# A change to a kernel

A Trainium2 kernel in raw Bass. Each change is traced through the code before it is run; then its result is given, and at the end why.

## The inputs

From the reference program:

~~~python
kernel_name = 'mk_recurrent_d2_jaxref_r8_e56ce1'
~~~

The reference program's inputs, by name, type and shape:

~~~text
L0_attn_x: float32 [4, 512, 128]
L0_attn_Wq: float32 [128, 128]
L0_attn_Wk: float32 [128, 128]
L0_attn_Wv: float32 [128, 128]
L0_attn_Wo: float32 [128, 128]
L0_attn_bo: float32 [128]
L0_attn_lambda_q1: float32 [8]
L0_attn_lambda_k1: float32 [8]
L0_attn_lambda_q2: float32 [8]
L0_attn_lambda_k2: float32 [8]
L0_attn_delta_gain: float32 [8]
L0_attn_cos_head_delta: float32 [8]
L0_attn_cos_logit_scale_raw: float32 []
L0_attn_subln_weight: float32 [16]
L0_ffn_Wqkv: float32 [384, 128]
L0_ffn_bqkv: float32 [384]
L0_ffn_Wo: float32 [128, 128]
L0_ffn_bo: float32 [128]
L0_ffn_g1: float32 [128]
L0_ffn_be1: float32 [128]
L0_ffn_g2: float32 [128]
L0_ffn_be2: float32 [128]
L0_ffn_Wg: float32 [8, 128]
L0_ffn_W1: float32 [8, 128, 512]
L0_ffn_b1: float32 [8, 512]
L0_ffn_W2: float32 [8, 512, 128]
L0_ffn_b2: float32 [8, 128]
L1_attn_in_proj_w: float32 [4, 512, 128]
L1_attn_conv_w: float32 [4, 256, 4]
L1_attn_conv_b: float32 [4, 256]
L1_attn_x_proj_w: float32 [4, 40, 256]
L1_attn_dt_proj_w: float32 [4, 256, 8]
L1_attn_dt_proj_b: float32 [4, 256]
L1_attn_A_log: float32 [4, 256, 16]
L1_attn_D: float32 [4, 256]
L1_attn_out_proj_w: float32 [4, 128, 256]
L1_ffn_router_w: float32 [8, 128]
L1_ffn_rg: float32 [8, 128, 512]
L1_ffn_ru: float32 [8, 128, 512]
L1_ffn_rd: float32 [8, 512, 128]
L1_ffn_sg: float32 [128, 1024]
L1_ffn_su: float32 [128, 1024]
L1_ffn_sd: float32 [1024, 128]
~~~

## The kernel

This version passes the check below. Parts that the changes do not touch are left out, as marked.

~~~python
import concourse.bass as bass
from concourse import mybir
from contextlib import ExitStack
fp32 = mybir.dt.float32
bf16 = mybir.dt.bfloat16
u32 = mybir.dt.uint32
ALU = mybir.AluOpType
ACT = mybir.ActivationFunctionType
AX = mybir.AxisListType
P = 128
B, N, D = 4, 512, 128
T = B * N
# ... lines 13 to 17 left out
    def __init__(self, engine, semaphore, start=0):
        self.engine, self.semaphore, self.done = engine, semaphore, start
    def __call__(self, instruction, then=None):
# ... lines 21 to 32 left out
def build_stages(nc, A, out):
    keep = ExitStack()
    with keep:
        def sb(stack, name, shape, dtype=fp32):
            return stack.enter_context(nc.sbuf_tensor(name, shape, dtype))
# ... lines 38 to 56 left out
        with keep0:
# ... lines 58 to 90 left out
            with st1:
# ... lines 92 to 137 left out
                with nc.Block() as block:
# ... lines 139 to 321 left out
                    def _(pool):
# ... lines 323 to 356 left out
                        for v in range(16):
                            weigh_values(v)
                            if v in (4, 6, 9, 12):
                                take_low_q((4, 6, 9, 12).index(v))
                    @block.scalar
                    def _(act):
# ... lines 363 to 390 left out
                        def norm_y(b):
                            act.wait_ge(s_yf, b + 1)
                            for t in range(4 * b, 4 * b + 4):
                                last = nc.scalar.activation(Y1[:, t, :], Y1[:, t, :], ACT.Identity, bias=off[:, t:t + 1], scale=rstd[:, t:t + 1])
# ... lines 395 to 544 left out
            with st2:
# ... lines 546 to 580 left out
                sem = lambda name: st2.enter_context(nc.semaphore(name))
# ... lines 582 to 597 left out
                with nc.Block() as block:
                    @block.sync
                    def _(sp):
# ... lines 601 to 626 left out
                        def turn(q, more):
                            for k in range(PER):
                                if more or k + AHEAD < PER:
# ... lines 630 to 634 left out
                                if k in (4, 5) and more:
# ... lines 636 to 645 left out
                    def _(pool):
# ... lines 647 to 682 left out
                        def turn(q, more):
                            for k in range(PER):
                                if k == PER // 2 and more:
                                    next_head(q, 0)
                                if more or k + AHEAD < PER:
                                    pool.wait_ge(s_dn, blk(q, k + 1))
                                    gather_weights(q, q * PER + (k + AHEAD), k % 2, k + AHEAD)
                            if more:
# ... lines 691 to 695 left out
                    def _(pe):
# ... lines 697 to 738 left out
                        def weigh(q, u, pair):
# ... lines 740 to 744 left out
                            for m in range(2):
                                for s in range(2):
                                    j = 2 * s + m
                                    mb = 2 * pair + m
                                    last = nc.tensor.matmul(bank_pv[32 * j:32 * j + 32, :], vh[i][:, 4 * b + mb, :], ex[:, u % 2, mb, s, :],
                                                            start=(pair == 0), stop=(pair == 1), tile_position=(0, 32 * j), skip_group_check=True)
# ... lines 751 to 937 left out
            with st3:
# ... lines 939 to 955 left out
                sem = lambda name: st3.enter_context(nc.semaphore(name))
# ... lines 957 to 963 left out
                with nc.Block() as block:
# ... lines 965 to 983 left out
                    def _(act):
                        def normed(b, dst, src, r, o, turn):
                            act.wait_ge(s_fac, 4 * turn + b + 1)
                            for t in range(4 * b, 4 * b + 4):
                                last = nc.scalar.activation(dst[:, t, :], src[:, t, :], ACT.Identity, bias=o[:, t:t + 1], scale=r[:, t:t + 1])
# ... lines 989 to 1100 left out
        with st4:
# ... lines 1102 to 1145 left out
            sem = lambda name: st4.enter_context(nc.semaphore(name))
# ... lines 1147 to 1157 left out
            with nc.Block() as block:
                @block.sync
                def _(sp):
# ... lines 1161 to 1198 left out
                    def turn(q, more):
                        for i in range(2):
                            if more:
# ... lines 1202 to 1260 left out
                def _(pe):
                    for s in (s_gu, s_od, s_tp, s_gu8, s_ed):
                        pe.sem_inc(s, LEAD)
                    mm = nc.tensor.matmul
                    pe.wait_ge(s_wr, 16 * 2)
                    for t in range(NT):
                        last = mm(r_bank[:, NE * t:NE * t + NE], XT[:, t // 4, P * (t % 4):P * (t % 4) + P], w_r[:, :], start=True, stop=True)
                    last.then_inc(s_lg4, 1)
                    pe.wait_ge(s_w4, 16 * 3)
                    def shared(c, fs):
                        for f in fs:
                            pe.wait_ge(s_hd, at(c, 8, f - 1))
                            mm(g_bank[f % 2][:, :], w_sg[:, P * f:P * f + P], XT[:, bass.ds(c, 1), :], start=True, stop=True)
                            mm(u_bank[f % 2][:, :], w_su[:, P * f:P * f + P], XT[:, bass.ds(c, 1), :], start=True, stop=True).then_inc(s_gu, 1)
                    def shared_down(c):
                        pe.wait_ge(s_hd, at(c, 8, 8))
                        pe.wait_ge(s_oc, at(c, 1, 0))
                        for t in range(4):
                            for f in range(8):
                                last = mm(o_bank[:, t, :], hid[:, 0, f, P * t:P * t + P], w_sd[:, f, :], start=(f == 0), stop=(f == 7))
# ... lines 1281 to 1284 left out
                    mm(x_bank[:, 0:P], below[:, :], sel[:, :, :].rearrange("p t e -> p (t e)"), start=True, stop=False)
                    mm(x_bank[:, 0:P], ones[:, :], cum[0][:, 0:NT, :].rearrange("p t e -> p (t e)"), start=False, stop=True).then_inc(s_rk, 1)
# ... lines 1287 to 1302 left out
                    def gate_up(q, i, f):
# ... lines 1304 to 1307 left out
                        mm(g_bank[f % 2][:, 0:CAP], w_rg[i][:, P * f:P * f + P], xgT[:, i, :], start=True, stop=True)
                        mm(u_bank[f % 2][:, 0:CAP], w_ru[i][:, P * f:P * f + P], xgT[:, i, :], start=True, stop=True).then_inc(s_gu8, 1)
                    def experts(q, more):
                        for i in range(2):
# ... lines 1312 to 1315 left out
                            elif more:
# ... lines 1317 to 1321 left out
                            elif more:
# ... lines 1323 to 1325 left out
                            for k in range(3):
                                r = min(P, CAP - P * k)
                                for f in range(4):
                                    last = mm(e_bank[0:r, k, :], hid[:, i, f, P * k:P * k + r], w_rd[i][:, f, :], start=(f == 0), stop=(f == 3))
# ... lines 1330 to 1336 left out
                def _(act):
# ... lines 1338 to 1367 left out
                    def experts(q, more):
                        for i in range(2):
# ... lines 1370 to 1373 left out
                            elif more:
# ... lines 1375 to 1379 left out
                            elif more:
# ... lines 1381 to 1453 left out
                        link(TT(cand[:, :, :], oh[i][:, :, :], kept[:, :, :], ALU.mult))
                        link(nc.vector.tensor_reduce(cols[:, 8 + i, :], cand[:, :, :], AX.X, ALU.add))
                    link(TT(share[:, :, :], cols[:, 3:5, :], cols[:, 8:10, :], ALU.mult))
                    dve.wait_ge(s_id, 32)
                    link(nc.vector.tensor_scalar(home[:, :], starts[:, :], lane[:, 0:1], None, ALU.add))
                    link(nc.vector.tensor_scalar(XR[:, :, D], home[:, :], -1.0, TOP, ALU.mult, ALU.add))
                    link(nc.vector.tensor_copy(XR[:, :, D + 1], share[:, 0, :]), s_rows)
                    with dve.Fori(1, 4) as c:
                        for f in range(8):
                            hidden(c, f)
                    with dve.Fori(0, 4) as q:
                        for i in range(2):
                            n = lambda per, k: at(q, 2 * per, i * per + k)
                            def take_homes():
                                dve.wait_ge(s_xg[i], q * 48 + 48)
                                dve.wait_ge(s_home, n(1, -1))
                                nc.vector.tensor_copy(part_of[:, i, :], xg[i][:, :, D + 1])
                                nc.vector.tensor_scalar(to_f[:, i, :], xg[i][:, :, D], -1.0, TOP, ALU.mult, ALU.add).then_inc(s_turned4, 1)
                                dve.wait_ge(s_turned4, q * 2 + (i + 1))
                                nc.vector.tensor_copy(to_u[i][:, :], to_f[:, i, :]).then_inc(s_to, 1)
                            for f in range(4):
                                if f == 2:
                                    take_homes()
                                dve.wait_ge(s_si8, n(4, f + 1))
                                if f == 0:
                                    dve.wait_ge(s_ed, n(1, -1))
                                TT(hid[:, i, f, 0:CAP], sil[:, f % 2, 0:CAP], u_bank[f % 2][:, 0:CAP], ALU.mult).then_inc(s_hd8, 1)
        keepx.close()
        st5 = ExitStack()
        with st5:
            UN = 32
            DR, HR, MR, GROUPS = 8, 8, 12, 4
            y_bank = [st5.enter_context(nc.psum_tensor(f"y_bank{i}", [P, 512], fp32)) for i in range(2)]
            dbx = [st5.enter_context(nc.psum_tensor(f"dbx{i}", [P, 512], fp32)) for i in range(3)]
            slots = st5.enter_context(nc.psum_tensor("slots", [P, 3, 512], fp32))
            slot = [slots[:, i, :] for i in range(3)]
            x_slot = [slot[1], slot[0]]
# ... lines 1491 to 1497 stand in the diff
            d_all = sb(st5, "d_all", [P, 4, 2])
            d_cur = sb(st5, "d_cur", [P, 2])
            d_diag = eo4[:, 0, 0:2, :]
            a_all = sb(st5, "a_all", [P, 4, UN])
            a_cur = sb(st5, "a_cur", [P, UN])
            fold = sb(st5, "fold_sb", [P, 32])
            dtr = sb(st5, "dtr", [P, 2, 8, 512])
            scaled = sb(st5, "scaled", [P, 3, 4, 8, 4, 32])
            Cc = sb(st5, "Cc", [P, 4, 512])
            BT = sb(st5, "BT", [P, 2, 4, 16])
            xc = sb(st5, "xc", [P, 2, 2, 512])
            du = sb(st5, "du", [P, 2, 512])
# ... lines 1510 to 1516 stand in the diff
            spread = hcm[:, MR - 1, :].rearrange("p (j c) -> p j c", c=P)
            back = dtr[:, 1, :, :].rearrange("p (i a) (t d) -> p i (a t) d", i=2, d=D)
            sem = lambda name: st5.enter_context(nc.semaphore(name))
            s_cst, s_wpre, s_wpost, s_wz, s_zero = map(sem, ("consts5", "pre_weights", "post_weights", "z_weights", "w_dt_cleared"))
            s_xi, s_z, s_xp, s_btp, s_dtp, s_dup, s_op = map(sem, ("xi_in_psum", "z_in_psum", "xproj_in_psum", "bT_in_psum", "dt_in_psum", "duT_in_psum", "out_in_psum"))
            s_xc, s_zs, s_dbc, s_dut, s_bt, s_ab, s_ln, s_out = map(sem, ("xc_ready", "zs_ready", "dbc_ready", "duT_ready", "bT_ready", "abs_and_exp_ready", "softplus_log", "x_of_layer"))
            s_ac, s_dd = map(sem, ("a_negated_and_of_layer", "d_diag_ready"))
            s_dt, s_dtc, s_dun, s_yv = map(sem, ("dt_in_psum_ready", "dt_copied", "du_ready", "yv_ready"))
            s_k = [sem(f"scaled_by_b{k}") for k in range(GROUPS)]
            s_bx, s_dec, s_sc, s_hc, s_ys, s_fm = map(sem, ("dbx_in_psum", "decay_ready", "scan_done", "hc_ready", "y_started", "hcm_folded"))
            s_bst, s_dst, s_cb = sem("bc_stored"), sem("dt_stored"), [sem(f"c_spread{k}") for k in range(GROUPS)]
            s_dtr = [sem(f"dt_spread{i}") for i in range(2)]
            s_gz, s_fin, s_turn, s_dsp, s_dcp = map(sem, ("ones_ready5", "mixture_steps", "turns_taken", "first_dt_spread", "first_dtr_ready"))
            s_gath = sem("shares_loaded")
            s_g6, s_t6, s_r6, s_x6 = map(sem, ("gate_ready", "s_by_token", "x_steps", "x_loaded"))
            s_o6 = sem("out_stored")
            x_last = dtr[:, 0, 0:4, :].rearrange("p a (t d) -> p (a t) d", d=D)
            turn_slot = (1, 0, 1, 0)
            units = [(p // 8, p % 8) for p in range(UN)]
            buffer_of = lambda l, n, k: (4 * (4 * l + n) + k) % 3
            ring_of = lambda l, b, p: (UN * (4 * l + b) + p) % MR
            at = lambda l, n, per, k: l * (4 * per) + (per * n + k)
            by_parity = lambda l, n, per: l * (2 * per) + per * (n // 2 + 1)
            def wait(engine, semaphore, value):
                if not (isinstance(value, int) and value <= 0):
                    engine.wait_ge(semaphore, value)
            bank_of = [p % 3 for p in range(6)] + [0, 1] + [p % 3 for p in range(24)]
            freed_by = lambda p: max([q for q in range(p) if bank_of[q] == bank_of[p]] + [q - UN for q in range(UN) if bank_of[q] == bank_of[p]])
            first = lambda l, b: isinstance(l, int) and l == 0 and b == 0
            layer = lambda l, n: l + 1 if n >= 4 else l
            more = lambda l, n: not (l == 3 and n >= 4)
            hc_after = [p // 2 * 2 + 2 for p in range(UN)]
            with nc.Block() as block:
                @block.sync
                def _(sp):
                    def turn(semaphore, value):
                        if not (isinstance(value, int) and value <= 0):
# ... lines 1554 to 1559 left out
                    def load_pre(l):
# ... lines 1561 to 1563 left out
                        for r, columns in ((0, slice(0, P)), (64, slice(P, 2 * P))):
                            sp.dma_start(w_dt[r:r + 8, columns], one(A["w_dt"])[:, :, columns].rearrange("o p e -> p (o e)")).then_inc(s_wpre, 16)
                        for r, h in ((40, 0), (72, 1)):
                            sp.dma_start(w_dt[r:r + 1, P * h:P * h + P].rearrange("o (h p) -> o h p", p=P), one(A["pre_cols"])[:, :, 2 + h:3 + h].rearrange("o p h -> o h p"), allow_slow_non_contiguous=True).then_inc(s_wpre, 16)
# ... lines 1568 to 1570 left out
                    def store_bc(l, n):
                        turn(s_dbc, at(l, n, 1, 1))
                        sp.dma_start(bc_dram[n % 2], dbc[8:40, :]).then_inc(s_bst, 16)
# ... lines 1574 to 1589 left out
                    def step(l, b):
# ... lines 1591 to 1593 left out
                        if not more(l, b + 1):
# ... lines 1595 to 1604 left out
                        if b == 2 and l < 3:
                            turn(s_dtp, at(l, 3, 2, 2))
# ... lines 1607 to 1644 left out
                def _(pool):
                    nc.gpsimd.memset(w_dt[:, :], 0.0).then_inc(s_zero, 1)
# ... lines 1647 to 1652 left out
                    def scale_by_b(l, n, k, x):
                        j, kk = x % 4, x // 4
                        if x % 8 == 0:
                            wait(pool, s_bx, at(l, n - 1, UN, 8 * k + 16))
                            pool.wait_ge(s_bt, at(l, n, 1, 1))
                            pool.wait_ge(s_dut, at(l, n, 1, 1))
                        nc.gpsimd.tensor_scalar(scaled[:, buffer_of(l, n, k), kk, :, j, :], duT[:, n % 2, kk, :].rearrange("p (g c) -> p g c", c=32),
                                                BT[:, n % 2, kk, 4 * k + j:4 * k + j + 1], 1.0, ALU.mult, ALU.mult).then_inc(s_k[k], 1)
# ... lines 1661 to 1671 left out
                    def step(l, b):
                        for p in range(1, UN, 2):
                            weigh(l, b, p)
                            if first(l, b) and p in (1, 3):
                                for x in range(4 * p - 4, 4 * p + 4):
                                    scale_by_b(l, b, 1, x)
                            elif first(l, b) and p in (5, 7):
                                for x in range(2 * p - 10, 2 * p - 6):
                                    scale_by_b(l, b, 2, x)
                            elif p in own_scales and not first(l, b):
                                k, some = own_scales[p]
                                for x in some:
                                    scale_by_b(l, b, k, x)
                            if p >= 23 and more(l, b + 1):
                                k, some = (1, (p - 23, p - 22)) if p < 31 else (2, (0, 1))
                                for x in some:
                                    scale_by_b(l, b + 1, k, x)
                    pool.wait_ge(s_bt, 1)
                    pool.wait_ge(s_dut, 1)
                    for x in range(10, 16):
                        scale_by_b(0, 0, 0, x)
# ... lines 1693 to 1698 left out
                def _(pe):
                    mm = nc.tensor.matmul
                    def xi(l, n, h, taps, dst=x_slot):
                        if taps[0] == 0:
                            if h == 1:
                                if layer(l, n) == 0:
                                    pe.wait_ge(s_wc, 16)
                                else:
                                    pe.wait_ge(s_win, 128 + 16 * layer(l, n))
                                if n >= 4:
                                    pe.wait_ge(s_out, at(l, n - 4, 1, 1))
                                else:
                                    wait(pe, s_out, at(l, n, 1, 1) - 4)
                                if dst is x_slot and not first(l, n):
                                    wait(pe, s_dtc, at(l, n - 1, 1, 2))
                            elif dst is x_slot:
                                wait(pe, s_dut, at(l, n, 1, 0))
                                wait(pe, s_k[0], at(l, n, 16, -8))
                        for d in taps:
                            last = mm(dst[h][:, d:512], w_tap[:, 3 - d, P * h:P * h + P], XT[:, n % 4, 0:512 - d], start=(d == 0), stop=(d == 3))
                        if taps[-1] == 3:
                            last.then_inc(s_xi, 1)
                    def z(l, n, h):
                        wait(pe, s_wz, layer(l, n) * 16)
                        pe.wait_ge(s_dut, at(l, n, 1, 1))
                        if h == 1:
                            pe.wait_ge(s_k[0], at(l, n, 16, 16))
                            wait(pe, s_out, at(l, n, 1, -1))
                        elif not first(l, n) and more(l, n + 1):
                            pe.wait_ge(s_xc, at(l, n + 1, 2, 1))
                        e = 256 + P * h
                        mm(slot[2 * h][:, :], w_in[:, e:e + P], XT[:, n % 4, :], start=True, stop=True).then_inc(s_z, 1)
                    def x_proj(l, n, h):
                        if h == 0:
                            if not first(l, n):
                                pe.wait_ge(s_zs, at(l, n - 1, 1, 1))
                            pe.wait_ge(s_xc, at(l, n, 2, 2))
                            pe.wait_ge(s_wpre, layer(l, n) * 112 + 112)
                        last = mm(slot[2][0:73, :], w_xp[:, h, :], xc[:, n % 2, h, :], start=(h == 0), stop=(h == 1))
                        if h == 1:
                            last.then_inc(s_xp, 1)
                    def turn_b(l, n):
                        pe.wait_ge(s_dbc, at(l, n, 1, 1))
                        for kk in range(4):
                            last = nc.tensor.transpose(slot[2][:, 40 * kk:40 * kk + 40], dbc[0:40, P * kk:P * kk + P], ident[0:40, 0:40])
                        last.then_inc(s_btp, 1)
# ... lines 1745 to 1751 stand in the diff
                            wait(pe, s_out, at(l, n - 1, 1, 0))
                        else:
                            pe.wait_ge(s_dtc, at(l, n, 1, 2))
                        pe.wait_ge(s_dun, at(l, n, 2, 2))
                        for q in range(4):
                            kk = 2 * i + q // 2
                            last = nc.tensor.transpose(slot[1 + i][:, P * q:P * q + P], du[:, q % 2, P * kk:P * kk + P], ident[:, :])
                        last.then_inc(s_dup, 1)
                    def out_proj(l, b, h):
                        if h == 0:
                            if more(l, b + 2):
                                pe.wait_ge(s_bt, at(l, b, 1, 3))
                            elif b == 2:
                                pe.wait_ge(s_zs, at(l, 3, 1, 1))
                            wait(pe, s_out, at(l, b, 1, 0))
                            pe.wait_ge(s_yv, at(l, b, 2, 2))
                            pe.wait_ge(s_wpost, l * 16 + (0 if b < 0 else 16))
                        last = mm(slot[2][:, :], w_out[:, h, :], zs[:, b % 2, h, :], start=(h == 0), stop=(h == 1))
                        if h == 1:
                            last.then_inc(s_op, 1)
                    def input_of(l, b, p):
                        k, g = units[p]
                        if g == 0:
                            pe.wait_ge(s_k[k], at(l, b, 16, 16))
                        if first(l, b) and p == 0:
                            pe.wait_ge(s_dcp, 8)
                        wait(pe, s_sc, at(l, b, UN, freed_by(p) + 1))
                        for kk in range(4):
                            last = nc.tensor.transpose(dbx[bank_of[p]][:, P * kk:P * kk + P], scaled[:, buffer_of(l, b, k), kk, g, :, :].rearrange("p j c -> p (j c)"), ident[:, :])
                        last.then_inc(s_bx, 1)
                    def start_y(l, b, h):
                        if h == 0:
                            pe.wait_ge(s_dd, l * 2 + 2)
                        wait(pe, s_yv, at(l, b, 2, h - 1))
                        for q in range(4):
                            c = slice(32 * q, 32 * q + 32)
                            last = mm(y_bank[h][c, :], d_diag[:, h, c], xc[:, b % 2, h, :], start=True, stop=False, tile_position=(0, 32 * q), skip_group_check=True)
                        last.then_inc(s_ys, 1)
                    def fold_quad(l, b, k, h):
                        p = 8 * k + 4 * h
                        pe.wait_ge(s_hc, at(l, b, UN, p + 4))
                        for q in range(4):
                            last = mm(y_bank[h][32 * q:32 * q + 32, :], fold[:, :], hcm[:, ring_of(l, b, p + q), :], start=False, stop=(k == 3), tile_position=(0, 32 * q), skip_group_check=True)
                        last.then_inc(s_fm, 1)
                    def step(l, b):
                        n = b + 1
                        for v in range(UN):
                            input_of(l, b, v)
                            if first(l, b) and v == 2:
                                xi(0, 1, 0, (2, 3), y_bank)
                                for h in (1, 0):
                                    z(0, 0, h)
                            late = 2 if first(l, b) else 0
                            if more(l, n):
                                if v == (3 if late else 0):
                                    for h in range(2):
                                        x_proj(l, n, h)
                                if v == 4 + late:
                                    dt_proj(l, n)
                                if v == (8 if late else 6):
                                    turn_b(l, n)
                                if v in (16, 18):
                                    turn_du(l, n, (v - 16) // 2)
                                if v == 29:
# ... lines 1816 to 1825 stand in the diff
                                if v == 6:
                                    fold_quad(l, b - 1, 3, 1)
                                if v in (11, 12):
                                    out_proj(l, b - 1, v - 11)
                            if v in (9, 10):
                                start_y(l, b, v - 9)
                            if v == 12:
                                fold_quad(l, b, 0, 0)
                            if v == 14:
                                fold_quad(l, b, 0, 1)
                            if v == 18:
                                fold_quad(l, b, 1, 0)
                            if v == 22:
                                fold_quad(l, b, 1, 1)
                            if v == 25:
                                fold_quad(l, b, 2, 0)
                            if v == 30:
                                fold_quad(l, b, 2, 1)
                            if l == 3 and b == 3 and v in (3, 6, 24):
                                turn_out((3, 6, 24).index(v))
                    def turn_out(b):
                        pe.wait_ge(s_out, at(3, b, 1, 1))
                        if b < 2:
                            pe.wait_ge(s_zs, at(3, 3, 1, 1))
                        else:
                            pe.wait_ge(s_r6, 2 * b - 3)
                        for t in range(4):
                            last = nc.tensor.transpose(slot[turn_slot[b]][:, P * t:P * t + P], XT[:, b, P * t:P * t + P], ident[:, :])
                        last.then_inc(s_t6, 1)
                    every = (0, 1, 2, 3)
                    for h in (1, 0):
                        xi(0, 0, h, every)
                    for h in range(2):
                        x_proj(0, 0, h)
                    turn_b(0, 0)
                    dt_proj(0, 0)
                    xi(0, 1, 1, every, y_bank)
                    xi(0, 1, 0, (0, 1), y_bank)
                    for h in range(2):
                        turn_du(0, 0, h)
                    pe.wait_ge(s_cst, 64)
                    for g in range(8):
                        pe.wait_ge(s_dtc, g // 4 + 1)
                        wait(pe, s_dcp, g - 2)
                        mm(dbx[g % 3][:, :], spread[:, g % 4, :], dt[:, g // 4, :], start=True, stop=True).then_inc(s_dsp, 1)
                    for b in range(4):
                        step(0, b)
                    for l in range(1, 4):
                        for b in range(4):
                            step(l, b)
                    fold_quad(3, 3, 3, 0)
                    fold_quad(3, 3, 3, 1)
                    for h in range(2):
                        out_proj(3, 3, h)
                    turn_out(3)
                @block.scalar
                def _(act):
                    def silu_xi(l, n, src=x_slot):
                        act.wait_ge(s_wpre, layer(l, n) * 112 + 112)
                        wait(act, s_ys, at(l, n - 1, 2, 0))
                        for h in (1, 0):
                            act.wait_ge(s_xi, at(l, n, 2, 2 - h))
                            nc.scalar.activation(xc[:, n % 2, h, :], src[h][:, :], ACT.Silu, bias=pre_cols[:, h:h + 1]).then_inc(s_xc, 1)
                    def silu_z(l, b):
                        wait(act, s_op, at(l, b, 1, -1))
                        act.wait_ge(s_z, at(l, b, 2, 2))
                        nc.scalar.activation(zs[:, b % 2, :, :], slots[:, 0:3:2, :], ACT.Silu).then_inc(s_zs, 1)
                    def copy_dbc(l, n):
# ... lines 1894 to 1900 stand in the diff
                        nc.scalar.activation(duT[:, n % 2, :, :].rearrange("p k c -> p (k c)"), slots[:, 1:3, :].rearrange("p i c -> p (i c)"), ACT.Copy).then_inc(s_dut, 1)
                    def copy_bt(l, n):
                        wait(act, s_k[2], at(l, n - 1, 16, 0))
                        act.wait_ge(s_btp, at(l, n, 1, 1))
                        nc.scalar.activation(BT[:, n % 2, :, :], slot[2][:, 0:160].rearrange("p (k c) -> p k c", c=40)[:, :, 8:24], ACT.Copy).then_inc(s_bt, 1)
                    def abs_dt(l, n):
                        wait(act, s_dst, at(l, n - 1, 16, 0))
                        act.wait_ge(s_dtp, at(l, n, 2, 2))
                        nc.scalar.activation(dt[:, :, :], slots[:, 0:2, :], ACT.Abs).then_inc(s_ab, 1)
                    def copy_dt(l, n):
                        act.wait_ge(s_dun, at(l, n, 2, 2))
                        nc.scalar.activation(dt[:, :, :], slots[:, 0:2, :], ACT.Copy).then_inc(s_dtc, 1)
                    def copy_first_dt(h):
                        act.wait_ge(s_dun, h + 1)
                        nc.scalar.activation(dt[:, h, :], slot[h][:, :], ACT.Copy).then_inc(s_dtc, 1)
                    def exp_dt(l, n):
                        act.wait_ge(s_ab, at(l, n, 2, 1))
                        nc.scalar.activation(dt[:, :, :], dt[:, :, :], ACT.Exp, scale=-1.0).then_inc(s_ab, 1)
                    def log_dt(l, n):
                        act.wait_ge(s_ab, at(l, n, 2, 2))
                        nc.scalar.activation(dt[:, :, :], dt[:, :, :], ACT.Ln, bias=1.0).then_inc(s_ln, 1)
                    def copy_out(l, b):
                        act.wait_ge(s_op, at(l, b, 1, 1))
                        nc.scalar.activation(XT[:, b % 4, :], slot[2][:, :], ACT.Copy).then_inc(s_out, 1)
                    def scale_by_b(l, n, k, x):
                        j, kk = x % 4, x // 4
                        if x % 8 == 0:
                            wait(act, s_bx, at(l, n - 1, UN, 8 * k + 16))
                            act.wait_ge(s_bt, at(l, n, 1, 1))
                            act.wait_ge(s_dut, at(l, n, 1, 1))
                        nc.scalar.activation(scaled[:, buffer_of(l, n, k), kk, :, j, :], duT[:, n % 2, kk, :].rearrange("p (g c) -> p g c", c=32),
                                             ACT.Copy, scale=BT[:, n % 2, kk, 4 * k + j:4 * k + j + 1]).then_inc(s_k[k], 1)
                    def d_of_layer(l):
                        wait(act, s_ys, at(l, 0, 2, 0))
                        nc.scalar.activation(d_cur[:, :], d_all[:, bass.ds(l, 1), :].rearrange("p l h -> p (l h)"), ACT.Copy).then_inc(s_ac, 1)
                        act.wait_ge(s_ac, l * 2 + 4)
# ... lines 1937 to 1942 left out
                    def decay(l, b, p):
                        k, g = units[p]
                        if first(l, b):
                            act.wait_ge(s_dcp, g + 1)
                        elif p == 0:
                            act.wait_ge(s_dtr[b % 2], by_parity(l, b, 64) - 64 * (1 - b % 2))
                        wait(act, s_sc, at(l, b, UN, p - DR + 1))
                        nc.scalar.activation(dec[:, p % DR, :], dtr[:, b % 2, g, :], ACT.Exp, scale=a_cur[:, 4 * g + k:4 * g + k + 1]).then_inc(s_dec, 1)
                    def step(l, b):
                        n = b + 1
                        if b == 0 and not first(l, b):
                            a_of_layer(l)
                        for w in range(UN):
                            decay(l, b, w)
                            if w == 1 and not first(l, b):
                                if more(l, n):
                                    silu_xi(l, n)
                                silu_z(l, b)
                                act.preload_act_table_set("natural_log_exp_and_others")
                            if w == 5 and first(l, b):
                                silu_xi(0, 1, y_bank)
                                silu_z(0, 0)
                                act.wait_ge(s_fin, 4)
                                nc.scalar.activation(GATE[:, :, :], GATE[:, :, :], ACT.Silu).then_inc(s_g6, 1)
                                act.preload_act_table_set("natural_log_exp_and_others")
                            if b == 0 and w == 6:
                                d_of_layer(l)
                            if more(l, n):
                                if w == (6 if first(l, b) else 3):
                                    copy_dbc(l, n)
                                if w == (9 if first(l, b) else 7):
                                    copy_bt(l, n)
                                if w == 8:
                                    abs_dt(l, n)
                                if w == 9:
                                    exp_dt(l, n)
                                if w == 10:
                                    log_dt(l, n)
                                if w == 15:
                                    copy_dt(l, n)
                                if w == 21:
                                    copy_dut(l, n)
                                if w >= 28:
                                    scale_by_b(l, n, 1, w - 20)
                            if w == 16 and not first(l, b):
                                copy_out(l, b - 1)
                            if w in (2, 4) and not first(l, b):
                                for x in (w + 10, w + 11):
                                    scale_by_b(l, b, 1, x)
                            if w in own_scales:
                                k, x = own_scales[w]
                                scale_by_b(l, b, k, x)
                                scale_by_b(l, b, k, x + 1)
                    own_scales = {5: (2, 8), 6: (2, 10), 11: (2, 12), 12: (2, 14), 13: (3, 0), 14: (3, 2), 16: (3, 4), 17: (3, 6), 19: (3, 8), 20: (3, 10), 22: (3, 12), 23: (3, 14)}
                    silu_xi(0, 0)
                    act.preload_act_table_set("natural_log_exp_and_others")
                    copy_dbc(0, 0)
                    copy_bt(0, 0)
                    abs_dt(0, 0)
                    exp_dt(0, 0)
                    log_dt(0, 0)
                    for h in range(2):
                        copy_first_dt(h)
                    act.wait_ge(s_cst, 64)
                    flat = a_all[:, :, :].rearrange("p l u -> p (l u)")
                    nc.scalar.activation(flat, flat, ACT.Exp).then_inc(s_ac, 1)
                    act.wait_ge(s_ac, 1)
                    nc.scalar.activation(flat, flat, ACT.Copy, scale=-1.0).then_inc(s_ac, 1)
                    act.wait_ge(s_ac, 2)
                    a_of_layer(0)
                    copy_dut(0, 0)
                    for x in range(10):
                        scale_by_b(0, 0, 0, x)
                    for b in range(4):
                        step(0, b)
                    for l in range(1, 4):
                        for b in range(4):
                            step(l, b)
                    copy_out(3, 3)
# ... lines 2022 to 2027 stand in the diff
                            dve.wait_ge(s_ln, at(l, n, 1, 1))
                        nc.vector.scalar_tensor_tensor(slot[h][:, :], slot[h][:, :], 0.0, dt[:, h, :], ALU.max, ALU.add).then_inc(s_dt, 1)
                    def make_du(l, n, h):
                        wait(dve, s_dup, at(l, n, 2, 0))
                        dve.wait_ge(s_dt, at(l, n, 2, h + 1))
                        dve.wait_ge(s_xc, at(l, n, 2, 2))
                        TT(du[:, h, :], slot[h][:, :], xc[:, n % 2, h, :], ALU.mult).then_inc(s_dun, 1)
                    def gate_y(l, b, h):
                        if h == 0:
                            dve.wait_ge(s_fm, at(l, b, 8, 8))
                            dve.wait_ge(s_zs, at(l, b, 1, 1))
                        TT(zs[:, b % 2, h, :], y_bank[h][:, :], zs[:, b % 2, h, :], ALU.mult).then_inc(s_yv, 1)
                    def mix(i, h):
                        dve.wait_ge(s_gath, 64)
                        if i == 1:
                            dve.wait_ge(s_fin, h + 1)
                        TT(GATE[:, 8 * h:8 * h + 8, :], GATE[:, 8 * h:8 * h + 8, :], back[:, i, 8 * h:8 * h + 8, :], ALU.add).then_inc(s_fin, 1)
                    def scale_by_b(l, n, kk):
# ... lines 2046 to 2052 stand in the diff
                           BT[:, n % 2, kk, 0:4].unsqueeze(1).unsqueeze(3).broadcast_to([P, 8, 4, 32]), ALU.mult).then_inc(s_k[0], 4)
                    def scan(l, b, p):
                        k, g = units[p]
                        dve.wait_ge(s_dec, at(l, b, UN, p + 1))
                        dve.wait_ge(s_bx, at(l, b, UN, p + 1))
                        wait(dve, s_hc, at(l, b, UN, hc_after[p - HR] if p >= HR else hc_after[p - HR + UN] - UN))
                        nc.vector.tensor_tensor_scan(hs[:, p % HR, :], dec[:, p % DR, :], dbx[bank_of[p]][:, :], 0.0, ALU.mult, ALU.add).then_inc(s_sc, 1)
                    def step(l, b):
# ... lines 2061 to 2068 stand in the diff
                                gate_out((9, 14, 29).index(u))
                            if u in (9, 10) and more(l, n):
                                make_dt(l, n, u - 9)
                            if u in (10, 11) and more(l, n):
                                make_du(l, n, u - 10)
                    def gate_out(b):
                        tl = slice(4 * b, 4 * b + 4)
                        dve.wait_ge(s_t6, b + 1)
                        dve.wait_ge(s_g6, 1)
                        TT(GATE[:, tl, :], slot[turn_slot[b]].rearrange("p (t d) -> p t d", d=D), GATE[:, tl, :], ALU.mult).then_inc(s_r6, 1)
                        dve.wait_ge(s_r6, 2 * b + 1)
                        dve.wait_ge(s_x6, 16)
                        TT(x_last[:, tl, :], x_last[:, tl, :], GATE[:, tl, :], ALU.add).then_inc(s_r6, 1)
                    for h in range(2):
                        make_dt(0, 0, h)
                        make_du(0, 0, h)
                    for i in range(2):
                        for h in range(2):
                            mix(i, h)
                    for g in range(8):
                        dve.wait_ge(s_dsp, g + 1)
                        nc.vector.tensor_copy(dtr[:, 0, g, :], dbx[g % 3][:, :]).then_inc(s_dcp, 1)
                    for b in range(4):
                        step(0, b)
                    for l in range(1, 4):
                        for b in range(4):
                            step(l, b)
                    for h in range(2):
                        gate_y(3, 3, h)
                    gate_out(3)
def laid_out(i):
    import numpy as np
    f = lambda name: np.asarray(i[name])
    row = lambda name: np.ascontiguousarray(f(name).reshape(-1))
    t2 = lambda a: np.ascontiguousarray(np.swapaxes(a, -1, -2))
    L = 4
    wrap = lambda a, n=1: np.concatenate([a, a[:n]], 0)
    part = np.arange(128)
    spread = np.stack([(np.arange(128)[:, None] == 32 * j + part[None] % 32) for j in range(4)], 1).astype(np.float32)
    a = {
# ... lines 2109 to 2122 left out
        "w_dt": wrap(t2(f("L1_attn_dt_proj_w"))),
# ... lines 2124 to 2146 left out
~~~

## The check

Each version is built for the chip and then run in the instruction-level simulator with its race detector on. The run must end, and the outputs must be finite and agree with the reference within bounds. A version can fail by a data race, a semaphore race, a deadlock, NaN or inf, wrong values, a read of memory that it has not written, or a refusal by the build. The simulator fills memory that was never written with NaN and refuses most reads of bytes that still belong to an earlier tile.

## Change 1, to the kernel above

~~~diff
--- before.py
+++ after.py
@@ -1491,7 +1491,7 @@
             dt_dram = nc.dram_tensor("dt_turn", [2, 256, 512], fp32).ap()
             bc_dram = nc.dram_tensor("bc_turn", [2, 32, 512], fp32).ap()
             w_xp = sb(st5, "w_xp", [P, 2, 73])
-            w_dt = sb(st5, "w_dt", [73, 256])
+            w_dt = sb(st5, "w_dt", [P, 256])
             one_row = sb(st5, "one_row", [73, 1])
             pre_cols = sb(st5, "pre_cols", [P, 4])
             w_out = sb(st5, "w_out", [P, 2, D])
@@ -1510,7 +1510,7 @@
             zs = sb(st5, "zs", [P, 2, 2, 512])
             dt = sb(st5, "dt", [P, 2, 512])
             duT = sb(st5, "duT", [P, 2, 4, 256])
-            dbc = sb(st5, "dbc", [73, 512])
+            dbc = sb(st5, "dbc", [P, 512])
             dec = sb(st5, "decay", [P, DR, 512])
             hs = sb(st5, "hs", [P, HR, 512])
             hcm = sb(st5, "hcm", [P, MR, 512])
@@ -1745,7 +1745,7 @@
                     def dt_proj(l, n):
                         pe.wait_ge(s_dbc, at(l, n, 1, 1))
                         mm(slot[0][:, :], w_dt[0:64, 0:P], dbc[0:64, :], start=True, stop=True, tile_position=(0, 0)).then_inc(s_dtp, 1)
-                        mm(slot[1][:, :], w_dt[64:73, P:2 * P], dbc[64:73, :], start=True, stop=True, tile_position=(64, 0)).then_inc(s_dtp, 1)
+                        mm(slot[1][:, :], w_dt[64:P, P:2 * P], dbc[64:P, :], start=True, stop=True, tile_position=(64, 0)).then_inc(s_dtp, 1)
                     def turn_du(l, n, i):
                         if i == 1:
                             pe.wait_ge(s_bt, at(l, n, 1, 1))
@@ -1816,10 +1816,10 @@
                                     for h in (1, 0):
                                         z(l, n, h)
                             if more(l, n + 1):
-                                if v in (17, 19, 20, 22):
-                                    xi(l, n + 1, 1, ((17, 19, 20, 22).index(v),))
-                                if v in (24, 25, 26, 27):
-                                    xi(l, n + 1, 0, ((24, 25, 26, 27).index(v),))
+                                if v in (17, 19, 20, 21):
+                                    xi(l, n + 1, 1, ((17, 19, 20, 21).index(v),))
+                                if v in (23, 24, 25, 26):
+                                    xi(l, n + 1, 0, (v - 23,))
                             if not first(l, b):
                                 if v == 1:
                                     fold_quad(l, b - 1, 3, 0)
@@ -1894,7 +1894,7 @@
                         wait(act, s_bst, at(l, n, 16, 0))
                         act.wait_ge(s_gz, 1)
                         act.wait_ge(s_xp, at(l, n, 1, 1))
-                        nc.scalar.activation(dbc[:, :], slot[2][0:73, :], ACT.Identity, bias=one_row[:, 0:1]).then_inc(s_dbc, 1)
+                        nc.scalar.activation(dbc[0:73, :], slot[2][0:73, :], ACT.Identity, bias=one_row[:, 0:1]).then_inc(s_dbc, 1)
                     def copy_dut(l, n):
                         wait(act, s_k[2], at(l, n - 1, 16, 0))
                         act.wait_ge(s_dup, at(l, n, 2, 2))
@@ -2022,6 +2022,7 @@
                 @block.vector
                 def _(dve):
                     TT = nc.vector.tensor_tensor
+                    nc.vector.memset(dbc[64:P, :], 0.0)
                     TT(one_row[:, :], ident[0:73, 40:41], ident[0:73, 72:73], ALU.add).then_inc(s_gz, 1)
                     def make_dt(l, n, h):
                         if h == 0:
@@ -2046,7 +2047,7 @@
                         if kk == 0:
                             wait(dve, s_bx, at(l, n - 1, UN, 16))
                             dve.wait_ge(s_bt, at(l, n, 1, 1))
-                            dve.wait_ge(s_dut, at(l, n, 1, 1))
+                            dve.wait_ge(s_dup, at(l, n, 2, 2))
                         columns = 256 * (kk % 2)
                         TT(scaled[:, buffer_of(l, n, 0), kk, :, :, :],
                            slot[1 + kk // 2][:, columns:columns + 256].rearrange("p (g c) -> p g c", c=32).unsqueeze(2).broadcast_to([P, 8, 4, 32]),
@@ -2061,8 +2062,8 @@
                         n = b + 1
                         for u in range(UN):
                             scan(l, b, u)
-                            if u in (20, 22, 24, 26) and more(l, n):
-                                scale_by_b(l, n, (u - 20) // 2)
+                            if u in (17, 19, 21, 23) and more(l, n):
+                                scale_by_b(l, n, (u - 17) // 2)
                             if u in (7, 8) and not first(l, b):
                                 gate_y(l, b - 1, u - 7)
                             if l == 3 and b == 3 and u in (9, 14, 29):
~~~

### Trace

1. The hunks in order.
- H1: `w_dt` grows from [73, 256] to [128, 256], SBUF.
- H2: `dbc` grows from [73, 512] to [128, 512], SBUF.
- H3: the second matmul of `dt_proj` contracts over partitions 64:128 of `w_dt` and `dbc` instead of 64:73; output `slot[1]`, semaphore `s_dtp`.
- H4: `xi` taps for batch n+1 move: h=1 last tap from v=22 to 21 (writes `x_slot[1]` = `slot[0]`); h=0 taps from v=24..27 to 23..26 (write `x_slot[0]` = `slot[1]`).
- H5: `copy_dbc` writes `dbc[0:73, :]`.
- H6: new VectorE `memset(dbc[64:P, :], 0.0)`, no semaphore, ahead of the `one_row` add that increments `s_gz`.
- H7: VectorE `scale_by_b` waits `s_dup >= at(l, n, 2, 2)` instead of `s_dut >= at(l, n, 1, 1)`; it reads `slot[1]`, `slot[2]`, `BT`.
- H8: VectorE `scale_by_b` runs at u = 17, 19, 21, 23 instead of 20, 22, 24, 26.

2. H1, H2, space. The bytes per partition stay 1 KiB and 2 KiB, and an allocation reserves its bytes on all 128 partitions either way. No growth.

3. H3, operands and writers. Both operands start at partition 64 with 64 rows, matching `tile_position=(64, 0)`. The two row tiles write different banks, `slot[0]` and `slot[1]`. Are rows 73:128 written? `nc.gpsimd.memset(w_dt[:, :], 0.0)` now covers 128 partitions, and H6 clears `dbc[64:128]`. The product over rows 73:128 is 0 × 0, so the sum is unchanged. The wait on `s_zero` ahead of the weight loads lies in left-out lines.

4. H5, H6, order on `dbc`. The memset overlaps `copy_dbc` on rows 64:73. `copy_dbc` has `act.wait_ge(s_gz, 1)`, and the increment rides on the VectorE instruction directly behind the memset. The Trainium skill, PSUM — Partial Sum Buffer, states that the VectorE queue is strict FIFO; that is issue order, and the memset carries no increment of its own. The chain memset, add, `s_gz`, `copy_dbc`, `s_dbc`, `dt_proj` therefore holds only through the later instruction's completion. Whether the detector accepts that, the Trainium skill does not say. This stays a possible race, on rows 64:73 and on the read of rows 73:128. The memset also has no wait in front of it; what separates it from the previous stage's use of those bytes is the block boundary, which is not printed.

5. H7, the banks. `slots` is [128, 3, 512] fp32, so each slot is one 2 KiB bank over all four quadrants. `turn_du(l, n, i)` writes `slot[1 + i]` and increments `s_dup` once per call, at PE steps v=16 and v=18. Two readers follow:
- ScalarE `copy_dut`: `act.wait_ge(s_dup, at(l, n, 2, 2))`, then reads `slots[:, 1:3, :]`, then increments `s_dut`.
- VectorE `scale_by_b`: reads `slot[1 + kk // 2][:, columns:columns + 256]`, that is `slot[1]` for kk=0,1 and `slot[2]` for kk=2,3.
In the passing version VectorE waited for `s_dut`, so its reads came after ScalarE's read of both banks completed.

6. H7, first trip, l=0, b=0, n=1. The prologue brings `s_dup` to 2 and `s_dut` to 1. `at(0, 1, 2, 2)` = 4, reached by `turn_du(0, 1, 1)` at v=18. ScalarE at w=21 waits `s_dup >= 4`. VectorE at u=17 now waits `s_dup >= 4` as well, plus `s_bx >= 16` and `s_bt >= 2`. The data is there for both, so the read-after-write on the transposes is closed by the new wait.

7. Does anything else put one reader behind the other? ScalarE after VectorE: `copy_dut` at w=21 follows `decay(0, 0, 21)`, which waits `s_sc >= 21 - 8 + 1` = 14, scan 13, well before u=17. Its other wait, `s_k[2] >= at(0, 0, 16, 0)` = 0, is skipped, and VectorE increments only `s_k[0]`. So `copy_dut` is not behind the kk=0 read. VectorE after ScalarE: kk=0 follows `scan(0, 0, 17)`, which waits `s_dec >= 18`, decay 17, issued before w=21. `s_bt >= 2` comes from `copy_bt` at w=9. `s_bx >= 18` is `input_of` v=17, whose `s_k[2] >= 16` wait is met by ScalarE at w=12. kk=1 follows scan 19, `s_dec >= 20`, still before `copy_dut`. kk=2 follows scan 21, `s_dec >= 22`, decay 21, the instruction issued just ahead of `copy_dut`. So kk=0, 1 and 2 are unordered against `copy_dut`. Only kk=3 comes behind a later ScalarE instruction: scan 22 waits `s_dec >= 23`, decay 22.

8. What the overlap is. Both accesses are reads. The Trainium skill, PSUM — Partial Sum Buffer, states that two different engines on one bank and quadrant at once raise a collision error, a ScalarE read against a VectorE read included and whatever the columns, and that colliding readers get wrong data. Both readers are released by the same increment, `s_dup` reaching 4. Middle trip, l=1, n=2: both wait `s_dup >= 14`. Last trip, l=3, n=3: both wait `s_dup >= 32`. The conflict on `slot[1]` and `slot[2]` recurs on every trip.

9. H4, h=0 taps onto `slot[1]`, first trip `xi(0, 2, 0, (0,))` at v=23. It waits `s_dut >= at(0, 2, 1, 0)` = 2, which is `copy_dut(0, 1)`, and `s_k[0] >= at(0, 2, 16, -8)` = 24. The prologue gives 16 (10 from ScalarE, 6 from GpSimd), and kk=0,1 add 4 each, giving 24. Both readers of `slot[1]` are finished before the write. For h=1, the first tap stays at v=17 with its `s_dtc` wait; only the accumulating last tap moves, after taps 0..2 in program order. `s_xi` still counts h=1 before h=0.

10. H8, deadlock. VectorE at u=17 needs PE's `turn_du` at v=18. PE before it: `input_of` 18 needs `s_sc >= freed_by(18) + 1`; `bank_of[18]` = 1 and `bank_of[15]` = 1, so scan 15, done. `turn_du` i=0 needs `s_dtc` from w=15 and `s_dun` from u=11. `xi` at v=17 needs the same `s_dtc`. PE at v=23 needs kk=1 at u=19, which needs `input_of` 19, earlier on PE, and `copy_dut` at w=21, which needs scan 13 and v=18. `input_of` 23 needs scan 20, behind kk=1, and scan 20 needs only decay 20, `input_of` 20 and earlier `s_hc`. No cycle appears in the printed waits.

11. H8, the `scaled` buffer. `buffer_of(0, 1, 0)` = 4 % 3 = 1, last used by group k=1 of batch 0, units 8..15. `wait(dve, s_bx, at(0, 0, 32, 16))` = 16 covers unit 15, so the earlier write is safe.

12. Weighing. Shapes, space, values and semaphore counts hold, and no deadlock shows. The memset of step 4 comes first in time but is only a possible fault, and it would also be a data race. The loss of the `s_dut` wait leaves ScalarE and VectorE reading the same PSUM banks unordered on every trip, first in step l=0, b=0. A pass would need the check to let two engines read one bank unordered. The forecast is a data race in the form of a PSUM bank conflict between `copy_dut` and VectorE `scale_by_b`.

Verdict before the run: it fails with a data race (chance of passing: 22 in 100).

### Result

The version failed with a data race.

~~~text
PsumBankConflict: PSUM bank conflict (core 0): DVE READ(slots) and the earlier Activation READ(slots) both use PSUM bank 6, partitions 0-31, and nothing orders them: the earlier instruction is Activation instruction #633 and engine DVE is only synchronized with Activation instructions through #622.
Prior Instruction I-12834 : ACT Activation wait:S[duT_in_psum]>=4 out=[dt.float32@duT_set+1024:[[2048, 128], [1, 1024]]] in=[dt.float32@slots_set+512:[[1536, 128], [1, 1024]], 0, 1, 0] func=ActivationFunctionType.Copy  update:S[duT_ready]++1
Current Instruction I-15086 : DVE TensorTensor out=[dt.float32@scaled_set+4096:[[12288, 128], [1, 1024]]] in=[dt.float32@slots_set+512:[[1536, 128], [32, 8], [0, 4], [1, 32]], dt.float32@BT_set+64:[[128, 128], [0, 8], [1, 4], [0, 32]]] op=AluOpType.mult  update:S[scaled_by_b0]+=4
~~~

## Trying a fix

Steps 5 to 8 found it: I-12834 is `copy_dut(0, 1)`, waiting `duT_in_psum` >= 4; I-15086 is VectorE `scale_by_b`, synchronized only through #622, not #633. VectorE must wait for `s_dut` again; reversing the order would instead make ScalarE wait until u=23.

~~~diff
--- before.py
+++ after.py
@@ -2048,5 +2048,5 @@
                             wait(dve, s_bx, at(l, n - 1, UN, 16))
                             dve.wait_ge(s_bt, at(l, n, 1, 1))
-                            dve.wait_ge(s_dup, at(l, n, 2, 2))
+                            dve.wait_ge(s_dut, at(l, n, 1, 1))
                         columns = 256 * (kk % 2)
                         TT(scaled[:, buffer_of(l, n, 0), kk, :, :, :],
~~~

`s_dut` follows both `s_dup` increments and ScalarE's read, so kk=0 to 3 become ordered. The earlier u=17 risks deadlock, but `copy_dut` at w=21 needs only scan 13 and PE v=18, which needs scan 15; scans up to 17 precede the wait. PE v=23 needs kk=1 at u=19, still reachable. The unsignalled memset remains a small risk, as do left-out lines. A pass is likely. Chance of passing: 88 in 100.

The patched version passed the check.

The run confirms that the restored `s_dut` wait cures the bank conflict; the patched version was not run on a chip. It gives up H7, and with it the overlap of VectorE's reads with `copy_dut`; the rest of the change stays. "needs only scan 13 and PE v=18" is incomplete beyond the first trip: `copy_dut` also waits for `s_k[2]`. That count is one that PE's `input_of` 16 of the step before has already waited for, so no cycle comes of it. Reversing the order in place would deadlock: scan 22 needs decay 22, behind `copy_dut`.

## Why change 1 failed

The deciding rule is the one that step 8 cites: two engines on one bank and quadrant at once collide, read against read included. A chip would be harmed whenever the two reads overlap, which can happen since both wait for the same increment (not run on a chip). Before the change the `s_dut` wait protected both reads: the copy itself increments `s_dut` on completion, so all four VectorE reads followed it.

The trace in hindsight. Steps 7 and 8 decided it, the first by finding no wait between the kk=0 read and `copy_dut`, the second by the read-against-read rule. One detail of step 7 is false: the `s_k[2] >= 16` wait stands in `input_of` 16, where `g == 0`, not in `input_of` 17; PE order carries it to 17, so the conclusion stands. The doubt of step 12, whether the check lets two engines read one bank unordered, is settled: it does not. The possible fault of step 4, the `dbc` memset without its own increment, stands unchanged in the patched version, so the simulator accepts it; the chip is not run. Step 4 is false in calling the block boundary not printed: the earlier stage's `with nc.Block() as block:` ends before `keepx.close()`, and the next one opens below it. What the end of a block makes the engines wait for is not printed. Step 3 rested on a left-out line (the `s_zero` wait), and step 9's count of 16 on calls outside the printed prologue being absent.

To carry over. When a wait in front of a PSUM read is moved from another engine's completion semaphore to the producer's semaphore, list every other engine that reads or writes the same bank and quadrant, and check that some wait still orders the two accesses, since two reads collide too.
